# A change to a kernel

A Trainium2 kernel in raw Bass. Each change is traced through the code before it is run; then its result is given, and at the end why.

## The inputs

The reference program's inputs, by name, type and shape:

~~~text
x: float32 [3125, 256]
src: int32 [50000]
dst: int32 [50000]
edge_attr_2: float32 [50000, 2]
edge_type_2: int32 [50000]
L0_gnn_W_forward: float32 [64, 256]
L0_gnn_W_reverse: float32 [64, 256]
L0_gnn_attn_forward: float32 [1, 4, 64]
L0_mix_Wq: float32 [256, 256]
L0_mix_Wkv: float32 [512, 256]
L0_mix_Wproj: float32 [256, 256]
L0_mix_bproj: float32 [256]
L0_ffn_router_w1: float32 [256, 128]
L0_ffn_router_b1: float32 [128]
L0_ffn_router_w2: float32 [128, 6]
L0_ffn_router_b2: float32 [6]
L0_ffn_expert_w1: float32 [6, 256, 256]
L0_ffn_expert_b1: float32 [6, 256]
L0_ffn_expert_w2: float32 [6, 256, 256]
L0_ffn_expert_b2: float32 [6, 256]
L0_ffn_expert_w3: float32 [6, 256, 256]
L0_ffn_expert_b3: float32 [6, 256]
L1_gnn_Wq: float32 [256, 256]
L1_gnn_bq: float32 [256]
L1_gnn_Wk: float32 [256, 256]
L1_gnn_bk: float32 [256]
L1_gnn_Wv: float32 [256, 256]
L1_gnn_bv: float32 [256]
L1_gnn_Wo: float32 [256, 256]
L1_gnn_bo: float32 [256]
L1_mix_W_qkv: float32 [256, 384]
L1_mix_W_out: float32 [128, 256]
L1_mix_b_out: float32 [256]
L1_ffn_attention_mask: float32 [8, 1, 1, 128]
L1_ffn_wr: float32 [256, 1]
L1_ffn_br: float32 [1]
L1_ffn_w1: float32 [256, 1024]
L1_ffn_b1: float32 [1024]
L1_ffn_w2: float32 [1024, 256]
L1_ffn_b2: float32 [256]
L2_gnn_W_rel: float32 [2, 256, 256]
L2_gnn_b_rel: float32 [2, 256]
L2_gnn_W_ih: float32 [1024, 256]
L2_gnn_b_ih: float32 [1024]
L2_gnn_b_hh: float32 [1024]
L2_gnn_W1: float32 [128, 256]
L2_gnn_b1: float32 [128]
L2_gnn_W2: float32 [128, 128]
L2_gnn_b2: float32 [128]
L2_gnn_W3: float32 [256, 128]
L2_gnn_b3: float32 [256]
L2_mix_Wqkv: float32 [256, 768]
L2_mix_Wout: float32 [256, 256]
L2_mix_gamma: float32 [256]
L2_ffn_router_w: float32 [8, 256]
L2_ffn_w1: float32 [8, 256, 256]
L2_ffn_b1: float32 [8, 256]
L2_ffn_w2: float32 [8, 256, 256]
L2_ffn_b2: float32 [8, 256]
L3_gnn_W1: float32 [256, 256]
L3_gnn_a_src1: float32 [4, 64]
L3_gnn_a_dst1: float32 [4, 64]
L3_gnn_b1: float32 [256]
L3_gnn_W2: float32 [256, 256]
L3_gnn_a_src2: float32 [1, 256]
L3_gnn_a_dst2: float32 [1, 256]
L3_gnn_b2: float32 [256]
L3_mix_Wq: float32 [256, 256]
L3_mix_Wk: float32 [256, 256]
L3_mix_Wv: float32 [256, 256]
L3_mix_Wm: float32 [256, 256]
L3_mix_W1: float32 [512, 512]
L3_mix_W2: float32 [512, 256]
L3_mix_g1: float32 [256]
L3_mix_b1: float32 [256]
L3_mix_g2: float32 [256]
L3_mix_b2: float32 [256]
L3_ffn_gate_w: float32 [256, 8]
L3_ffn_gate_b: float32 [8]
L3_ffn_w1: float32 [8, 256, 1024]
L3_ffn_b1: float32 [8, 1024]
L3_ffn_w2: float32 [8, 1024, 256]
L3_ffn_b2: float32 [8, 256]
~~~

## The kernel

This version passes the check below. Parts that the changes do not touch are left out, as marked.

~~~python
from contextlib import ExitStack, contextmanager
import numpy as np
import concourse.bass as bass
from concourse import mybir
F32 = mybir.dt.float32
BF16 = mybir.dt.bfloat16
I32 = mybir.dt.int32
U32 = mybir.dt.uint32
ALU = mybir.AluOpType
ACT = mybir.ActivationFunctionType
X = mybir.AxisListType.X
DVE_ONLY = [mybir.EngineType.DVE]
PE_ONLY = [mybir.EngineType.PE]
ds = bass.ds
P = 128
# ... lines 16 to 28 left out
SB = 8
ST = -(-(E // P + NT) // (2 * SB)) * 2 * SB
# ... lines 31 to 36 left out
        self.eng, self.sem, self.base, self.k = eng, sem, 0, 0
    def __call__(self, ins, meanwhile=None):
# ... lines 39 to 57 left out
class Stage:
    def __init__(self, kit, name):
        self.kit, self.nc, self.name = kit, kit.nc, name
# ... lines 61 to 63 left out
    def sb(self, name, shape, dt=F32):
        return self.ctx.enter_context(self.nc.sbuf_tensor(f"{self.name}_{name}", shape, dt))
    def ps(self, name, shape, dt=F32):
        return self.ctx.enter_context(self.nc.psum_tensor(f"{self.name}_{name}", shape, dt))
    def sem(self, name):
        s = self.nc.alloc_semaphore(f"{self.name}_{name}")
        self.sems.append(s)
        return s
# ... lines 72 to 76 left out
def bcast(ap, n, at):
    shape = list(ap.shape)
    shape.insert(at, n)
    return ap.unsqueeze(at).to_broadcast(shape)
def rank_edges(kit, name, orders, room):
# ... lines 82 to 84 left out
    with Stage(kit, name) as s:
# ... lines 86 to 103 left out
        after = s.sb("after", [P, NT])
# ... lines 105 to 121 left out
        loaded, blanked, blank_set, dve_chain = (s.sem(n) for n in ("loaded", "blanked", "blank_set", "dve_chain"))
        scattered = [s.sem(f"scattered{b}") for b in range(4)]
        cast, hot, histogram, totals, prefix, based, begins = ({} for _ in range(7))
# ... lines 125 to 292 left out
            def _(pool):
                pool.wait_ge(recorded[0], 6)
                pool.wait_ge(blanked, 2 * 16 * (ST // 32))
                scatter_slots(pool, orders[0], scattered, placed[0])
# ... lines 297 to 309 left out
NB = ST // SB
SEQ = 2 * SB + 1
def prepare(kit, name, slots, to, heads, directed):
    nc = kit.nc
    chunks = [(c, min(P, ST - c)) for c in range(0, ST, P)]
    with Stage(kit, name) as s:
# ... lines 316 to 318 left out
        lo = s.sb("lo", [P, ST])
# ... lines 320 to 327 left out
        through = s.sb("through", [1, ST])
# ... lines 329 to 333 left out
        loaded, keyed, copied, rowed, turned, walled, stored, chain = (
            s.sem(n) for n in ("loaded", "keyed", "copied", "rowed", "turned", "walled", "stored", "chain"))
# ... lines 336 to 402 left out
def sum_pass(kit, name, order, row_table, acc):
    nc = kit.nc
    F = row_table.shape[1]
    RING = 4
    TURNS = NB // RING
    buckets = order["buckets"]
    with Stage(kit, name) as s:
# ... lines 410 to 418 stand in the diff
            def _(sp):
                sp.dma_start(index[:], order["rel"]).then_inc(loaded, 16)
                sp.dma_start(lo[:], order["lo"]).then_inc(loaded, 16)
                sp.wait_ge(loaded, 32)
            @block.gpsimd
            def _(pool):
                pool.wait_ge(loaded, 32)
                for n in range(NB):
                    if n >= RING:
                        pool.wait_ge(summed, (n - RING + 1) * SB)
                    for k in range(SB):
                        t = n * SB + k
                        pool.indirect_dma_start(
                            rows[:, n % RING, k, :], None, row_table,
                            bass.IndirectOffsetOnAxis(index[:, t:t + 1].bitcast(U32), 0)).then_inc(gathered[n % RING], 16)
            @block.tensor
            def _(pe):
                with pe.Fori(0, TURNS) as i:
                    for u in range(RING):
                        n = i * RING + u
                        pe.wait_ge(hotted, n + 1)
# ... lines 440 to 458 stand in the diff
                        for k in range(SB):
                            dve.wait_ge(summed, n * SB + (k + 1))
# ... lines 461 to 467 stand in the diff
    W = V + 1
    F = H * W
    M = F + H
    R = SB * H
    KW = D if kind == "dot" else 0
    keyed = kind != "dual"
    RW = row_table.shape[1]
    RWS = RW if kind == "dual" else KW + M
    LAG = 1 if kind == "dot" else 2
    RING = LAG + 2
    UNROLL = 6 if RING == 3 else 4
# ... lines 479 to 485 stand in the diff
    act_heads = {"dual": 3, "dot": 0, "add": 2 if H > 1 else 1}[kind]
    buckets = order["buckets"]
# ... lines 488 to 490 left out
    KEYS = RING * H
    with Stage(kit, name) as s:
        index = s.sb("index", [P, ST], I32)
        lo = s.sb("lo", [P, ST])
        last = s.sb("last", [P, ST])
        rows = s.sb("rows", [P, RING, SB, RWS])
        hot = s.sb("hot", [P, RING, SB, P])
# ... lines 498 to 518 left out
        if keyed:
            lo_rows = s.sb("lo_rows", [P, 2, SB * P], BF16)
            hot_t = s.sb("hot_t", [P, 2, SB * P], F32 if kind == "dot" else BF16)
            lined = [s.sem(f"lined{b}") for b in range(2)]
        if kind == "dot":
            ps_key = s.ps("ps_key", [P, 2, 512])
            asked = s.sb("asked", [P, SB, KW])
            spread = s.sem("spread")
        if kind == "add":
            key_sum = s.sb("key_sum", [P, R])
# ... lines 529 to 545 stand in the diff
            return rhs[:, c % RING] if kind == "dual" else rows[:, c % RING, :, KW:KW + M]
        def parts(c):
            return values(c)[:, :, 0:F].rearrange("p k (h w) -> p k h w", h=H)
# ... lines 549 to 559 left out
        with nc.Block() as block:
            @block.sync
            def _(sp):
                n = 3
                sp.dma_start(index[:], order["other"]).then_inc(loaded, 16)
                sp.dma_start(lo[:], order["lo"]).then_inc(loaded, 16)
# ... lines 566 to 583 left out
            def _(pool):
                pool.wait_ge(loaded, 64 if kind == "dual" else 48)
                for n in range(NB):
                    if n >= RING and kind == "dual":
                        pool.wait_ge(used, n - RING + 1)
                    for k in range(SB):
                        t = n * SB + k
                        if n >= RING and kind != "dual":
                            pool.wait_ge(summed, (n - RING) * SB + k + 1)
                        pool.indirect_dma_start(
                            rows[:, n % RING, k, 0:RW], None, row_table,
                            bass.IndirectOffsetOnAxis(index[:, t:t + 1].bitcast(U32), 0)).then_inc(gathered[n % RING], 16)
            @block.vector
# ... lines 597 to 605 stand in the diff
                        dve.wait_ge(expanded, (n - 1) * (SB // 2 if kind == "dot" else 2))
                    v.tensor_scalar(hot_t[:, c % 2, :], lo_rows[:, c % 2, :], kit.node[:, 0:1], None,
                                    ALU.is_equal).then_inc(columns_hot, 1)
                def score_rows(n, c, ring_turn):
                    g = rows[:, c % RING]
                    out = by_head(score)
                    dve.wait_ge(gathered[c % RING], ring_turn * (16 * SB) + 16 * SB)
                    if kind == "dot":
# ... lines 614 to 616 left out
                        if c >= 1:
                            dve.wait_ge(lowered, n)
                        v.tensor_reduce(out, g[:, :, 0:KW].rearrange("p k (h v) -> p k h v", h=H), X,
                                        ALU.add).then_inc(scored, 1)
                    if kind == "add":
                        dve.wait_ge(expanded, n * 2 + 2)
                        if c >= 1:
                            dve.wait_ge(lowered, n)
                        parts3 = ps_c[:, KEYS:KEYS + 3 * R].rearrange("p (k h three) -> p k h three", h=H, three=3)
                        link(v.tensor_reduce(key_sum[:].rearrange("p (k h) -> p k h", h=H), parts3, X, ALU.add))
                        link(v.tensor_tensor(out, g[:, :, F:M], key_sum[:].rearrange("p (k h) -> p k h", h=H), ALU.add))
                        v.scalar_tensor_tensor(out=score, in0=score, scalar=0.2, in1=score, op0=ALU.mult,
                                               op1=ALU.max).then_inc(scored, 1)
                    if kind == "dual":
                        if c >= 2:
                            dve.wait_ge(weighed_act, n - 1)
# ... lines 633 to 680 left out
                def weigh(n, c):
# ... lines 682 to 685 left out
                    scale = bcast(parts(c)[:, :, act_heads:H, V], V, 3)
# ... lines 687 to 695 left out
                def merge(n, c, r, tiles):
                    for k in tiles:
                        dve.wait_ge(summed, n * SB + (k + 1))
                        if k == 0:
                            dve.wait_ge(rescaled, n + 1)
                        else:
                            dve.wait_ge(merged, n * SB + (k + BANKS))
                        a = acc[:, ds(r[k], 1), :].squeeze(1)
                        v.tensor_tensor(a, ps_sum[:, (c * SB + k) % BANKS, 0:M], a, ALU.add).then_inc(merged, 1)
                def step(n, c, ring_turn, wall_turn):
                    new, old = c < NB, c >= LAG
                    m, d = n - LAG, c - LAG
                    if new:
                        score_rows(n, c, ring_turn)
                    if old:
                        r = nc.values_load_multi_w_load_instructions(
                            buckets[:, ds(m * SB, SB)], engines=DVE_ONLY, min_val=0, max_val=NT - 1,
                            skip_runtime_bounds_check_because="a count of 1 to NT buckets begun, less one")[1]
                        rescale(m, d, r)
# ... lines 715 to 722 stand in the diff
                        weigh(n - 1, c - 1)
                    if new:
                        chain_maxima(n, c)
                    if old:
                        merge(m, d, r, (1, 2))
                    if new:
# ... lines 729 to 737 left out
                    if old:
                        merge(m, d, r, (6, 7) if LAG == 1 and new else (5, 6, 7))
# ... lines 740 to 742 left out
                link(v.memset(chain_wall[:, :, H * SEQ:H * SEQ + 1], -BIG))
                link(v.memset(minus[:], -1.0))
# ... lines 745 to 751 stand in the diff
                links = 5 + {"dual": 2, "add": 2, "dot": 0}[kind]
                steps(lambda count: link.loop(count, UNROLL * links), step)
            @block.tensor
            def _(pe):
# ... lines 756 to 759 left out
                def expand_keys(n, c, r, j):
                    pe.wait_ge(columns_hot, n + 1)
                    if c:
                        pe.wait_ge(scored, n)
                    for k in range(4 * j, 4 * j + 4):
                        ins = nc.tensor.matmul(ps_c[:, KEYS + k * PARTS:KEYS + (k + 1) * PARTS], hot_t[:, c % 2, k * P:(k + 1) * P],
                                               key_rows[:, ds(r[k], 1), :].squeeze(1), start=True, stop=True)
                    ins.then_inc(expanded, 1)
                def expand_pair(n, c, r, j):
                    pe.wait_ge(columns_hot, n + 1)
                    if c or j >= 2:
                        pe.wait_ge(spread, n * (SB // 2) + (j - 1))
                    for k in (2 * j, 2 * j + 1):
                        ins = nc.tensor.matmul(ps_key[:, j % 2, (k % 2) * D:(k % 2 + 1) * D], hot_t[:, c % 2, k * P:(k + 1) * P],
                                               key_rows[:, ds(r[k], 1), :].squeeze(1), start=True, stop=True)
                    ins.then_inc(expanded, 1)
# ... lines 776 to 778 left out
                def stay_busy(count):
                    for _ in range(count):
                        nc.tensor.matmul(ps_idle[:], idle[:, 0:P], idle[:, 0:512], start=True, stop=True)
# ... lines 782 to 799 left out
                def spread_factor(n, c):
                    at_ = (c % RING) * H
                    to = ps_c[:, at_:at_ + H]
                    pe.wait_ge(fell, n + 1)
# ... lines 804 to 814 stand in the diff
                                pe.wait_ge(weighed_act, n + 1)
                            if act_heads < H:
                                pe.wait_ge(weighed_dve, n + 1)
                        pe.wait_ge(merged, n * SB + (k + 1))
                        nc.tensor.matmul(ps_sum[:, (c * SB + k) % BANKS, 0:M], hot[:, c % RING, k, :], values(c)[:, k, :],
                                         start=True, stop=True).then_inc(summed, 1)
                def step(n, c, ring_turn, wall_turn):
                    new, old, more = c < NB, c >= LAG, keyed and c + 1 < NB
                    m, d = n - LAG, c - LAG
                    later = kind == "dot" and c + 2 < NB
                    if more and kind == "dot":
                        r = 4 * [None] + list(key_registers(n + 1, 4, 4))
                    elif more:
                        r = key_registers(n + 1)
# ... lines 829 to 879 stand in the diff
                            expand_pair(n + 2, c + 2, r, j)
                if keyed:
                    r = key_registers(0)
                    for j in range(4 if kind == "dot" else 2):
                        if kind == "dot":
                            expand_pair(0, 0, r, j)
                        else:
                            expand_keys(0, 0, r, j)
                if kind == "dot":
                    r = key_registers(1, 0, 4)
                    for j in (0, 1):
                        expand_pair(1, 1, r, j)
# ... lines 892 to 897 stand in the diff
                        act.wait_ge(used, n)
                    nc.scalar.copy(asked[:, 2 * j:2 * j + 2, :].rearrange("p k w -> p (k w)"),
                                   ps_key[:, j % 2, :]).then_inc(spread, 1)
                def fall_factor(n, c):
                    act.wait_ge(chained, n * 3 + 3)
                    if c:
                        act.wait_ge(factored, n)
                    nc.scalar.activation(factor[:], fall[:], ACT.Exp).then_inc(raised, 1)
                    act.wait_ge(raised, n + 1)
                    nc.scalar.activation(factor[:], factor[:], ACT.Identity, bias=minus[:]).then_inc(fell, 1)
                def weights(n, c):
                    act.wait_ge(lowered, n + 1)
                    if kind == "dual" and c >= RING:
                        act.wait_ge(summed, (n - (RING - 1)) * SB)
                    nc.scalar.activation(parts(c)[:, :, :, V], by_head(shifted[:]), ACT.Exp).then_inc(weighted, 1)
                def weigh(n, c):
# ... lines 914 to 916 left out
                    for k in range(SB):
                        for h in range(act_heads):
                            out = parts(c)[:, k, h, 0:V]
                            src = msg[:, c % 2, k, 0:V] if kind == "dual" else out
                            ins = nc.scalar.activation(out, src, ACT.Copy, scale=parts(c)[:, k, h, V:V + 1])
# ... lines 922 to 939 stand in the diff
                steps(lambda count: act.Fori(0, count), step)
def at(buf, f, c):
# ... lines 942 to 945 left out
def layernorm(kit, name, src, dst, gamma=None, beta=None, add_to=None):
# ... lines 947 to 956 left out
        averaged, centred, squared, spread, rooted, inverted, sent, normed, chain = (
            s.sem(n) for n in ("averaged", "centred", "squared", "spread", "rooted", "inverted", "sent", "normed", "chain"))
# ... lines 959 to 989 left out
            def _(act):
                for c in range(NC):
                    act.wait_ge(centred, c + 1)
                    if c >= 2:
                        act.wait_ge(spread, c - 1)
                    nc.scalar.activation(square[:, c % 2], chunk(dst, c), ACT.Square).then_inc(squared, 1)
                act.wait_ge(spread, NC)
                nc.scalar.activation(root[:], ps_var[0:NC, 0:CW], ACT.Sqrt, bias=kit.eps[0:NC, :]).then_inc(rooted, 1)
# ... lines 998 to 1022 left out
    def __init__(self, w, src, dst, bias=None, func="linear", add=False, blocks=None, scale=1.0,
                 floor=0.0, plus=0.0, other=None):
        self.floor, self.plus, self.other = floor, plus, other
        self.w, self.src, self.dst, self.bias, self.func, self.add = w, src, dst, bias, func, add
        self.ins = sum(x.shape[1] for x in (src if isinstance(src, tuple) else (src,)))
        self.outs = blocks or w.shape[2] // P
        self.scale = scale
# ... lines 1030 to 1032 left out
def layers(kit, name, stack, loads=(), last=None):
# ... lines 1034 to 1038 left out
    with Stage(kit, name) as s:
# ... lines 1040 to 1042 left out
        loaded, made_act, taken_act, made_dve, taken_dve, lowered, raised, chain = (
            s.sem(n) for n in ("loaded", "made_act", "taken_act", "made_dve", "taken_dve", "lowered", "raised", "chain"))
        with nc.Block() as block:
            @block.sync
            def _(sp):
                for to, frm in loads:
                    sp.dma_start(to, frm).then_inc(loaded, 16)
                if loads:
                    sp.wait_ge(loaded, 16 * len(loads))
# ... lines 1052 to 1077 left out
            def _(act):
# ... lines 1079 to 1083 left out
                with act.Fori(0, NC) as c:
                    a = d = e = 0
                    for y in stack:
                        for o in range(y.outs):
                            if not y.dve:
                                act.wait_ge(made_act, c * acts + (a + 1))
                                nc.scalar.activation(y.dst[:, o, :], ps_act[:, a % 4, 0:CW], y.func,
                                                     bias=y.bias[:, o:o + 1] if y.bias is not None else 0.0,
                                                     scale=y.scale).then_inc(taken_act, 1)
                                a += 1
                            else:
                                d += 1
                                if y.func == "elu1":
# ... lines 1097 to 1101 left out
                                    nc.scalar.activation(power[:, e % 2, :], ps_dve[:, (d - 1) % 4, 0:CW], ACT.Relu,
                                                         scale=-1.0).then_inc(lowered, 1)
                                    act.wait_ge(lowered, c * elus + (e + 1))
                                    nc.scalar.activation(power[:, e % 2, :], power[:, e % 2, :], ACT.Exp,
                                                         scale=-1.0).then_inc(raised, 1)
# ... lines 1107 to 1147 left out
def turn_rows(kit, name, rows, dst, add=False, bias=None):
    nc = kit.nc
    W = min(P, rows.shape[2])
# ... lines 1151 to 1202 left out
def rows_of(kit, name, groups, finish, loads=(), sink=None, links=0, setup=None):
# ... lines 1204 to 1210 left out
        ps = [s.ps(f"ps{j}", [P, 2, 512]) for j in range(len(groups))]
        loaded, staged, made, taken, chain, set_up = (
            s.sem(n) for n in ("loaded", "staged", "made", "taken", "chain", "set_up"))
# ... lines 1214 to 1288 left out
def context(kit, name, ksrc, wk, vsrc, wv, halves, out, elu, den=None, col_scale=None, scale=1.0):
# ... lines 1290 to 1293 left out
    with Stage(kit, name) as s:
# ... lines 1295 to 1303 left out
        staged, made, lowered, raised, taken, summed, set_up, chain, ready = (
# ... lines 1305 to 1401 left out
def soft_keys(kit, name, kt, total):
    nc = kit.nc
    halves = kt.shape[1]
    with Stage(kit, name) as s:
        top = s.sb("top", [P, halves])
        neg = s.sb("neg", [P, halves])
        maxed, raised, chain = s.sem("maxed"), s.sem("raised"), s.sem("chain")
        with nc.Block() as block:
            @block.vector
            def _(dve):
                link = Chain(dve, chain)
                link(nc.vector.tensor_reduce(top[:], kt[:, :, 0:N], X, ALU.max))
                nc.vector.tensor_scalar(neg[:], top[:], -1.0, None, ALU.mult).then_inc(maxed, 1)
            @block.scalar
            def _(act):
                act.wait_ge(maxed, 1)
                for h in range(halves):
                    nc.scalar.activation(kt[:, h, 0:N], kt[:, h, 0:N], ACT.Exp, bias=neg[:, h:h + 1],
                                         accum_out=total[:, h:h + 1]).then_inc(raised, 1)
def top_two(kit, name, logits, experts, comb, probs_weight):
    nc = kit.nc
    E_ = experts
    with Stage(kit, name) as s:
# ... lines 1425 to 1431 left out
        ready, raised, chain = s.sem("ready"), s.sem("raised"), s.sem("chain")
        with nc.Block() as block:
            @block.scalar
            def _(act):
                act.wait_ge(ready, 1)
                nc.scalar.activation(p[:], p[:], ACT.Exp).then_inc(raised, 1)
                if not probs_weight:
                    act.wait_ge(ready, 2)
                    nc.scalar.activation(t[:], t[:], ACT.Exp).then_inc(raised, 1)
# ... lines 1441 to 1476 left out
def experts(kit, name, xnt, x, weights, biases, last_bias, comb_t, func, to_scatter=None):
# ... lines 1478 to 1484 left out
    with Stage(kit, name) as s:
# ... lines 1486 to 1493 left out
        with nc.Block() as block:
            @block.gpsimd
            def _(pool):
                if to_scatter:
                    scatter_slots(pool, to_scatter, scattered)
# ... lines 1499 to 1541 left out
            def _(act):
                act.sem_inc(taken, 4)
                with act.Fori(0, NC) as c:
                    for e in range(EX):
                        for l in range(hid):
                            for o in range(HB):
# ... lines 1548 to 1551 left out
                                nc.scalar.activation(hidden[l][:, e % B, o, :], ps_h[:, a % 4, 0:CW], func,
                                                     bias=biases[l][:, e, o:o + 1]).then_inc(taken, 1)
# ... lines 1554 to 1570 left out
        rows = s.sb("rows", [64, 2, D])
        a = s.sb("a", [64, 4])
        ps = s.ps("ps", [P, 4, 4])
        loaded, made, placed = s.sem("loaded"), s.sem("made"), s.sem("placed")
        with nc.Block() as block:
            @block.sync
            def _(sp):
                sp.dma_start(rows[:], w_rows).then_inc(loaded, 16)
                sp.dma_start(a[:], attn_t).then_inc(loaded, 16)
                sp.dma_start(w_pair[:, :, 0:64], kit.dram["L0_w_fwd"]).then_inc(loaded, 16)
                sp.dma_start(w_pair[:, :, 68:132], kit.dram["L0_w_rev"]).then_inc(loaded, 16)
                sp.wait_ge(loaded, 64)
            @block.tensor
            def _(pe):
                pe.wait_ge(loaded, 64)
                for d in range(2):
                    for f in range(2):
                        ins = nc.tensor.matmul(ps[:, 2 * d + f, :], rows[:, d, f * P:(f + 1) * P], a[:], start=True,
                                               stop=True)
                ins.then_inc(made, 1)
            @block.vector
            def _(dve):
                dve.wait_ge(made, 1)
                for d in range(2):
                    nc.vector.tensor_copy(w_pair[:, :, 68 * d + 64:68 * d + 68], ps[:, 2 * d:2 * d + 2, :])
def finish_directed(kit, name, acc, out):
    nc = kit.nc
    H, V = 4, 65
    with Stage(kit, name) as s:
# ... lines 1600 to 1608 left out
        maxed, turned, spread, fallen, raised, chain, all_max = (
# ... lines 1610 to 1633 left out
            def _(pe):
                pe.wait_ge(maxed, 1)
                nc.tensor.transpose(ps_t[0:H, 0:P], top[:], kit.ident[:]).then_inc(turned, 1)
                pe.wait_ge(all_max, 1)
                nc.tensor.matmul(ps_b[:, 0:H], kit.ones[0:H, :], diag[:], start=True, stop=True).then_inc(spread, 1)
            @block.scalar
            def _(act):
                act.wait_ge(fallen, 1)
                nc.scalar.activation(f[:], f[:], ACT.Exp).then_inc(raised, 1)
def finish_softmax(kit, name, acc, heads, width, out, own_score=None, own_dram=None):
    nc = kit.nc
    H, V = heads, width
    with Stage(kit, name) as s:
        z = s.sb("z", [P, NT, H])
        if own_dram is not None:
            own = s.sb("own", [P, NT, H * V])
            new = s.sb("new", [P, NT, H])
            mx = s.sb("mx", [P, NT, H])
            fall = s.sb("fall", [P, 2, NT, H])
        loaded, fallen, raised, chain = (s.sem(n) for n in ("loaded", "fallen", "raised", "chain"))
        with nc.Block() as block:
            @block.sync
            def _(sp):
                if own_dram is not None:
                    sp.dma_start(own[:], own_dram[0:NP, 0:H * V].rearrange("(t p) w -> p t w", p=P)
                                 ).then_inc(loaded, 16)
                    sp.wait_ge(loaded, 16)
            @block.scalar
            def _(act):
                if own_dram is not None:
                    act.wait_ge(fallen, 1)
                    nc.scalar.activation(fall[:], fall[:], ACT.Exp).then_inc(raised, 1)
# ... lines 1666 to 1701 left out
        loaded, cleared, compared, counted, own, chain = (
            s.sem(n) for n in ("loaded", "cleared", "compared", "counted", "own", "chain"))
        with nc.Block() as block:
            @block.sync
            def _(sp):
                sp.dma_start(real[:], kit.dram["node_real"]).then_inc(loaded, 16)
                sp.wait_ge(loaded, 16)
            @block.gpsimd
            def _(pool):
                nc.gpsimd.memset(comb_t, 0.0).then_inc(cleared, 1)
            @block.tensor
            def _(pe):
                for t in range(NT):
                    pe.wait_ge(compared, upto[t])
                    for j, (c, w) in enumerate(banks):
                        ins = nc.tensor.matmul(ps_rank[0:1, j, 0:w], ones_b[:], beaten[:, t % 3, c:c + w],
                                               start=t == 0, stop=t == NT - 1)
                    ins.then_inc(counted, 1)
# ... lines 1720 to 1755 left out
def gates(kit, name, agg, w, bias, hn):
    nc = kit.nc
    with Stage(kit, name) as s:
# ... lines 1759 to 1761 left out
        ps = s.ps("ps", [P, 6, 512])
# ... lines 1763 to 1765 left out
        with nc.Block() as block:
            @block.tensor
            def _(pe):
                with pe.Fori(0, NC) as c:
                    for o in range(6):
                        pe.wait_ge(taken, c * 6 + (o + 1))
                        for f in range(2):
                            ins = nc.tensor.matmul(ps[:, o, 0:CW], w[:, f, o * P:(o + 1) * P],
                                                   agg[:, f, ds(c * CW, CW)], start=f == 0, stop=f == 1)
                        ins.then_inc(made, 1)
            @block.scalar
            def _(act):
                act.sem_inc(taken, 6)
                act.wait_ge(celled, 1)
                with act.Fori(0, NC) as c:
                    for o in range(6):
# ... lines 1782 to 1784 left out
                        nc.scalar.activation(gate[:, o, :], ps[:, o, 0:CW], ACT.Tanh if o in (2, 3) else ACT.Sigmoid,
                                             bias=b[:, o:o + 1]).then_inc(taken, 1)
# ... lines 1787 to 1804 left out
        lowered, raised, divided, chain = (s.sem(n) for n in ("lowered", "raised", "divided", "chain"))
# ... lines 1806 to 1832 left out
            def _(act):
                def one(t, u):
                    act.wait_ge(lowered, t + 1)
                    nc.scalar.activation(e[:, u, :], shifted[:, u, :], ACT.Exp).then_inc(raised, 1)
                with act.Fori(0, PAIRS) as i:
                    one(i * 2, 0)
                    one(i * 2 + 1, 1)
                one(NT - 1, 0)
# ... lines 1841 to 1862 left out
        loaded, ready, raised, chosen, counted, chain = (
            s.sem(n) for n in ("loaded", "ready", "raised", "chosen", "counted", "chain"))
        with nc.Block() as block:
            @block.sync
            def _(sp):
                sp.dma_start(spare[:], kit.dram["node_spare"]).then_inc(loaded, 16)
                sp.dma_start(real[:], kit.dram["node_real"]).then_inc(loaded, 16)
                sp.wait_ge(loaded, 32)
            @block.scalar
            def _(act):
                act.wait_ge(ready, 1)
                nc.scalar.activation(p[:], p[:], ACT.Exp).then_inc(raised, 1)
            @block.tensor
            def _(pe):
                pe.wait_ge(chosen, 1)
                flat = one[:].rearrange("p t e -> p (t e)")
                nc.tensor.matmul(ps_in[:, 0:NT * E_], kit.later[:], flat, start=True, stop=True)
                nc.tensor.matmul(ps_all[:, 0:NT * E_], kit.ones[:], flat, start=True, stop=True).then_inc(counted, 1)
# ... lines 1881 to 1918 left out
def move_rows(kit, name, rows, table, place, scatter, blank=None):
# ... lines 1920 to 1926 left out
            def _(dve):
                nc.vector.memset(zero[:], 0.0).then_inc(cleared, 1)
            @block.sync
            def _(sp):
                sp.wait_ge(cleared, 1)
                if scatter:
                    n = table.shape[0] * D // (P * 2048)
                    for j in range(n):
                        sp.dma_start(table[j * 1024:(j + 1) * 1024, :].rearrange("(p a) d -> p (a d)", p=P),
                                     zero[:]).then_inc(cleaned, 16)
                    sp.wait_ge(cleaned, 16 * n)
# ... lines 1938 to 1960 left out
        rows = s.sb("rows", [P, 2, CAPT, D])
# ... lines 1962 to 1964 left out
        loaded = [s.sem(f"loaded{b}") for b in range(2)]
        stored = [s.sem(f"stored{b}") for b in range(2)]
        turned, copied, made, taken, summed, written = (
            s.sem(n) for n in ("turned", "copied", "made", "taken", "summed", "written"))
# ... lines 1969 to 2053 left out
            def _(dve):
                nc.vector.tensor_tensor(rows, rows, bcast(scale, rows.shape[2], 2), ALU.mult)
def constants(kit, ctx):
    nc = kit.nc
    kit.ident = ctx.enter_context(nc.sbuf_tensor("ident", [P, P], F32))
    kit.iota = ctx.enter_context(nc.sbuf_tensor("iota", [P, P], F32))
    kit.earlier = ctx.enter_context(nc.sbuf_tensor("earlier", [P, P], F32))
    kit.later = ctx.enter_context(nc.sbuf_tensor("later", [P, P], F32))
    kit.tile_no = ctx.enter_context(nc.sbuf_tensor("tile_no", [P, ST], F32))
    kit.ones = ctx.enter_context(nc.sbuf_tensor("ones", [P, P], F32))
    kit.mean = ctx.enter_context(nc.sbuf_tensor("mean", [P, P], F32))
    kit.mean_to = ctx.enter_context(nc.sbuf_tensor("mean_to", [P, NC, NC], F32))
    kit.node = ctx.enter_context(nc.sbuf_tensor("node", [P, 1], F32))
    kit.eps = ctx.enter_context(nc.sbuf_tensor("eps", [P, 1], F32))
    kit.heads = ctx.enter_context(nc.sbuf_tensor("heads", [P, P], F32))
    kit.pick = ctx.enter_context(nc.sbuf_tensor("pick", [P, 8, P], F32))
    with Stage(kit, "constants") as s:
        loaded, filled, cleared = s.sem("loaded"), s.sem("filled"), s.sem("cleared")
        with nc.Block() as block:
            @block.sync
            def _(sp):
                for name, to in (("ident", kit.ident), ("iota", kit.iota), ("earlier", kit.earlier),
                                 ("later", kit.later), ("tile_no", kit.tile_no), ("heads", kit.heads), ("pick", kit.pick), ("node", kit.node)):
                    sp.dma_start(to[:], kit.dram[name]).then_inc(loaded, 16)
                sp.wait_ge(loaded, 16 * 8)
            @block.vector
            def _(dve):
                nc.vector.memset(kit.ones[:], 1.0).then_inc(filled, 1)
                nc.vector.memset(kit.mean[:], 1.0 / D).then_inc(filled, 1)
                nc.vector.memset(kit.eps[:], 1e-5).then_inc(filled, 1)
                nc.vector.memset(kit.mean_to[:], 0.0).then_inc(cleared, 1)
                dve.wait_ge(cleared, 1)
                nc.vector.memset(kit.mean_to[:].rearrange("p a b -> p (a b)")[:, 0:NC * NC:NC + 1], 1.0 / D
                                 ).then_inc(filled, 1)
# ... lines 2088 to 2090 left out
        loaded = s.sem("loaded")
        with nc.Block() as block:
            @block.sync
            def _(sp):
                for to, frm in pairs:
                    sp.dma_start(to, frm).then_inc(loaded, 16)
                sp.wait_ge(loaded, 16 * len(pairs))
# ... lines 2098 to 2102 left out
            def _(dve):
                nc.vector.memset(buf, 0.0)
def add_in(kit, name, x, other, bias=None):
# ... lines 2106 to 2109 left out
            def _(dve):
                for f in range(2):
                    nc.vector.scalar_tensor_tensor(out=x[:, f, :], in0=other[:, f, :],
                                                   scalar=bias[:, f:f + 1] if bias is not None else 0.0,
                                                   in1=x[:, f, :], op0=ALU.add, op1=ALU.add)
# ... lines 2115 to 2119 left out
            def _(dve):
                for f in range(2):
                    nc.vector.tensor_scalar(x[:, f, :], x[:, f, :], gamma[:, f:f + 1], beta[:, f:f + 1], ALU.mult,
                                            ALU.add)
# ... lines 2124 to 2127 left out
        low, raised, chain = s.sem("low"), s.sem("raised"), s.sem("chain")
# ... lines 2129 to 2140 left out
            def _(act):
                for f in range(2):
                    act.wait_ge(low, f + 1)
                    nc.scalar.activation(e[:, f, :], e[:, f, :], ACT.Exp).then_inc(raised, 1)
class Memory:
    def __init__(self, kit):
        self.kit, self.ctx = kit, ExitStack()
    def __enter__(self):
        return self
    def __call__(self, name, shape, dt=F32):
        return self.ctx.enter_context(self.kit.nc.sbuf_tensor(name, shape, dt))[:]
# ... lines 2152 to 2168 left out
        def sink(sp, t, u, extra, sem=None):
# ... lines 2170 to 2177 left out
        rows = m("L0_rows", [P, NT, D])
# ... lines 2179 to 2226 left out
        def sink(sp, t, u, extra, sem=None):
# ... lines 2228 to 2234 left out
        rows = m("L1_rows", [P, NT, D])
# ... lines 2236 to 2314 left out
def attend(kit, name, j, heads, src, order, table, rows):
    nc = kit.nc
    V = D // heads + 1
    F = heads * V
# ... lines 2319 to 2352 left out
        chain = s.sem("chain")
        with nc.Block() as block:
            @block.vector
            def _(dve):
                link = Chain(dve, chain)
                v = nc.vector
                link(v.tensor_copy(parts[0], value))
                link(v.tensor_tensor(left[:], value, parts[0], ALU.subtract))
                link(v.tensor_copy(parts[1], left[:]))
                link(v.tensor_tensor(left[:], left[:], parts[1], ALU.subtract))
                link(v.tensor_copy(parts[2], left[:]))
# ... lines 2364 to 2366 left out
        chain = s.sem("chain")
        with nc.Block() as block:
            @block.vector
            def _(dve):
                link = Chain(dve, chain)
                link(nc.vector.tensor_tensor(out, a, b, ALU.add))
                nc.vector.scalar_tensor_tensor(out=out, in0=out, scalar=0.2, in1=out, op0=ALU.mult, op1=ALU.max)
# ... lines 2374 to 2377 left out
        rows, gb1, gb2 = m("L3_rows", [P, NT, D]), *m.loaded("L3_gb1", "L3_gb2")
# ... lines 2379 to 2401 left out
        back, scale = m("L3_back", [P, NT], U32), m("L3_scale", [P, NT])
# ... lines 2403 to 2413 left out
        rows = m("L3_taken", [P, NT, D])
# ... lines 2415 to 2428 left out
    kit = Kit(nc, dram)
# ... lines 2430 to 2485 left out
    o["iota"] = np.tile(r.astype(np.float32), (P, 1))
# ... lines 2487 to 2587 left out
~~~

## The check

Each version is built for the chip and then run in the instruction-level simulator with its race detector on. The run must end, and the outputs must be finite and agree with the reference within bounds. A version can fail by a data race, a semaphore race, a deadlock, NaN or inf, wrong values, a read of memory that it has not written, or a refusal by the build. The simulator fills memory that was never written with NaN and refuses most reads of bytes that still belong to an earlier tile.

## Change 1, to the kernel above

~~~diff
--- before.py
+++ after.py
@@ -410,9 +410,9 @@
         index = s.sb("index", [P, ST], I32)
         lo = s.sb("lo", [P, ST])
         rows = s.sb("rows", [P, RING, SB, F])
-        hot = s.sb("hot", [P, 2, SB, P])
+        hot = s.sb("hot", [P, RING, SB, P])
         ps_sum = s.ps("ps_sum", [P, 4, 512])
-        loaded, hotted, summed, merged = (s.sem(n) for n in ("loaded", "hotted", "summed", "merged"))
+        loaded, apart, hotted, summed, merged = (s.sem(n) for n in ("loaded", "apart", "hotted", "summed", "merged"))
         gathered = [s.sem(f"gathered{b}") for b in range(RING)]
         with nc.Block() as block:
             @block.sync
@@ -440,19 +440,32 @@
                         pe.wait_ge(gathered[u], i * (16 * SB) + 16 * SB)
                         for k in range(SB):
                             pe.wait_ge(merged, n * SB + (k + 1))
-                            nc.tensor.matmul(ps_sum[:, k % 4, 0:F], hot[:, u % 2, k, :], rows[:, u, k, :],
+                            nc.tensor.matmul(ps_sum[:, k % 4, 0:F], hot[:, u, k, :], rows[:, u, k, :],
                                              start=True, stop=True).then_inc(summed, 1)
-            @block.vector
-            def _(dve):
+            @block.scalar
+            def _(act):
+                act.wait_ge(loaded, 32)
                 def hots(n, u):
-                    nc.vector.tensor_tensor(hot[:, u % 2], bcast(kit.iota[:], SB, 1),
-                                            bcast(lo[:, ds(n * SB, SB)], P, 2), ALU.is_equal).then_inc(hotted, 1)
+                    for k in range(SB):
+                        ins = nc.scalar.activation(hot[:, u, k, :], kit.iota[:], ACT.Abs, scale=-1.0,
+                                                   bias=lo[:, ds(n * SB + k, 1)])
+                    ins.then_inc(apart, 1)
+                    act.wait_ge(apart, n + 1)
+                    nc.scalar.activation(hot[:, u], hot[:, u], ACT.Relu, scale=-1.0,
+                                         bias=kit.ones[:, 0:1]).then_inc(hotted, 1)
+                for u in range(RING):
+                    hots(u, u)
+                with act.Fori(0, TURNS - 1) as i:
+                    for u in range(RING):
+                        act.wait_ge(summed, i * (RING * SB) + (u + 1) * SB)
+                        hots(i * RING + RING + u, u)
+            @block.vector
+            def _(dve):
                 nc.vector.memset(acc[:], 0.0).then_inc(merged, 4)
                 dve.wait_ge(loaded, 32)
                 with dve.Fori(0, TURNS) as i:
                     for u in range(RING):
                         n = i * RING + u
-                        hots(n, u)
                         r = nc.values_load_multi_w_load_instructions(
                             buckets[:, ds(n * SB, SB)], engines=DVE_ONLY, min_val=0, max_val=NT - 1,
                             skip_runtime_bounds_check_because="a count of 1 to NT buckets begun, less one")[1]
@@ -461,7 +474,7 @@
                             dve.wait_ge(merged, n * SB + (k + 4))
                             a = acc[:, ds(r[k], 1), :].squeeze(1)
                             nc.vector.tensor_tensor(a, ps_sum[:, k % 4, 0:F], a, ALU.add).then_inc(merged, 1)
-FILLS = {'dual': 2, 'dot': 2, 'add': 1}
+IDLE = {"dual": (4, 3, 3, 2), "dot": (0, 2, 3, 1), "add": (1, 3, 3, 2)}
 def edge_pass(kit, name, kind, order, row_table, key_rows, heads, width, acc):
     nc = kit.nc
     H, V = heads, width
@@ -479,7 +492,7 @@
     BEGIN = 4
     BANKS = 3 if kind == "dot" else 4
     AHEAD = 2 if kind == "dot" else 1
-    FILL = FILLS[kind]
+    AT_SCORE, AT_ROWS, AT_CHAIN, AT_BACK = IDLE[kind]
     PARTS = 3 * H
     HALF = RW // 2
     assert (NB - BEGIN) % UNROLL == 0 and UNROLL * SB % BANKS == 0
@@ -529,17 +542,16 @@
         ps_sum = s.ps("ps_sum", [P, BANKS, 512])
         ps_a = s.ps("ps_a", [P, 512])
         ps_c = s.ps("ps_c", [P, 512])
-        if FILL:
-            ps_idle = s.ps("ps_idle", [P, 512])
-            idle = kit.pick[:].rearrange("p e n -> p (e n)").bitcast(BF16)
+        ps_idle = s.ps("ps_idle", [P, 512])
+        idle = kit.pick[:].rearrange("p e n -> p (e n)").bitcast(BF16)
         loaded, hotted, columns_hot, expanded, used = (
             s.sem(n) for n in ("loaded", "hotted", "columns_hot", "expanded", "used"))
         scored, turned, maxed, rowed, chained, fell, factored = (
             s.sem(n) for n in ("scored", "turned", "maxed", "rowed", "chained", "fell", "factored"))
         columned, widened, returned, lowered, listed, weighted = (
             s.sem(n) for n in ("columned", "widened", "returned", "lowered", "listed", "weighted"))
-        weighed_act, weighed_dve, summed, merged, rescaled, raised, chain = (
-            s.sem(n) for n in ("weighed_act", "weighed_dve", "summed", "merged", "rescaled", "raised", "chain"))
+        weighed_act, weighed_dve, summed, merged, rescaled, raised, apart, chain = (
+            s.sem(n) for n in ("weighed_act", "weighed_dve", "summed", "merged", "rescaled", "raised", "apart", "chain"))
         gathered = [s.sem(f"gathered{b}") for b in range(RING)]
         walled = [s.sem(f"walled{b}") for b in range(2)]
         def values(c):
@@ -597,9 +609,6 @@
             def _(dve):
                 link = Chain(dve, chain)
                 v = nc.vector
-                def hots(n, c):
-                    v.tensor_tensor(hot[:, c % RING], bcast(kit.iota[:], SB, 1), bcast(lo[:, ds(n * SB, SB)], P, 2),
-                                    ALU.is_equal).then_inc(hotted, 1)
                 def hot_columns(n, c, turn):
                     dve.wait_ge(lined[c % 2], turn * 16 + 16)
                     if c >= 2:
@@ -715,8 +724,6 @@
                         merge(m, d, r, (0,))
                     if new:
                         tile_maxima(n, c, wall_turn)
-                    if c + 1 < NB:
-                        hots(n + 1, c + 1)
                     if keyed and c + AHEAD < NB:
                         hot_columns(n + AHEAD, c + AHEAD, wall_turn + (AHEAD + c % 2) // 2)
                     if LAG == 2 and 1 <= c <= NB:
@@ -745,7 +752,6 @@
                 v.memset(acc[:], 0.0).then_inc(merged, BANKS)
                 dve.wait_ge(loaded, 64 if kind == "dual" else 48)
                 dve.wait_ge(merged, BANKS)
-                hots(0, 0)
                 if keyed:
                     for c in range(AHEAD):
                         hot_columns(c, c, 0)
@@ -804,11 +810,13 @@
                     if c >= LAG:
                         pe.wait_ge(rescaled, n - (LAG - 1))
                     begin = hot[0:1, c % RING, 0, :]
+                    pe.wait_ge(hotted, n + 1)
                     nc.tensor.matmul(to, kit.ones[0:1, :], kit.ones[0:1, 0:H], start=True, stop=False)
                     nc.tensor.matmul(to, begin, factor[:], start=False, stop=True).then_inc(factored, 1)
                 def sums(n, c, tiles):
                     for k in tiles:
                         if k == 0:
+                            pe.wait_ge(hotted, n + 1)
                             pe.wait_ge(listed, n + 1)
                             pe.wait_ge(weighted, n + 1)
                             if act_heads:
@@ -829,51 +837,29 @@
                     def add(*tiles):
                         if old:
                             sums(m, d, tiles)
-                    def expand(*halves_):
-                        for j in halves_:
-                            if more and kind == "add":
-                                expand_keys(n + 1, c + 1, r, j)
-                    stay_busy(FILL)
+                    add(*range(BANKS))
+                    if kind == "dot" and more:
+                        expand_pair(n + 1, c + 1, r, 2)
+                        expand_pair(n + 1, c + 1, r, 3)
+                    stay_busy(AT_SCORE)
                     if new:
                         turn_scores(n, c)
-                    stay_busy(FILL)
-                    add(0, 1)
-                    if kind == "dual":
-                        add(2, 3)
-                    stay_busy(FILL)
+                    stay_busy(AT_ROWS)
                     if new:
                         row_maxima(n, c)
-                    if kind != "dual":
-                        add(2)
-                    else:
-                        add(4)
-                    stay_busy(FILL)
+                    add(BANKS)
+                    stay_busy(AT_CHAIN)
+                    if more and kind == "add":
+                        expand_keys(n + 1, c + 1, r, 0)
+                        expand_keys(n + 1, c + 1, r, 1)
                     if new:
                         column_maxima(n, c)
-                    stay_busy(FILL)
-                    if kind == "dot" and more:
-                        expand_pair(n + 1, c + 1, r, 2)
-                    if kind == "add":
-                        add(3, 4)
-                    if kind == "dual":
-                        add(5, 6)
-                        stay_busy(FILL)
-                    expand(0)
+                    add(BANKS + 1, BANKS + 2)
+                    stay_busy(AT_BACK)
                     if new:
                         turn_back(n, c)
-                    if kind == "dot":
-                        add(3, 4)
-                    if kind != "dual":
-                        add(5)
-                    if new:
                         spread_factor(n, c)
-                    expand(1)
-                    if kind == "dot" and more:
-                        expand_pair(n + 1, c + 1, r, 3)
-                    if kind == "dual":
-                        add(7)
-                    else:
-                        add(6, 7)
+                    add(*range(BANKS + 3, SB))
                     if later:
                         r = key_registers(n + 2, 0, 4)
                         for j in (0, 1):
@@ -892,6 +878,17 @@
                 steps(lambda count: pe.Fori(0, count), step)
             @block.scalar
             def _(act):
+                def hots(n, c):
+                    if c >= RING:
+                        act.wait_ge(summed, (n - RING + 1) * SB)
+                        act.wait_ge(factored, n - RING + 1)
+                    for k in range(SB):
+                        ins = nc.scalar.activation(hot[:, c % RING, k, :], kit.iota[:], ACT.Abs, scale=-1.0,
+                                                   bias=lo[:, ds(n * SB + k, 1)])
+                    ins.then_inc(apart, 1)
+                    act.wait_ge(apart, n + 1)
+                    nc.scalar.activation(hot[:, c % RING], hot[:, c % RING], ACT.Relu, scale=-1.0,
+                                         bias=kit.ones[:, 0:1]).then_inc(hotted, 1)
                 def copy_asked(n, c, j):
                     act.wait_ge(expanded, n * (SB // 2) + (j + 1))
                     if c:
@@ -922,18 +919,16 @@
                     ins.then_inc(weighed_act, 1)
                 def step(n, c, ring_turn, wall_turn):
                     if kind == "dot" and c + 1 < NB:
-                        for j in (0, 1):
+                        for j in range(4):
                             copy_asked(n + 1, c + 1, j)
                     if c < NB:
                         fall_factor(n, c)
-                    if kind == "dot" and c + 1 < NB:
-                        copy_asked(n + 1, c + 1, 2)
-                    if c < NB:
                         weights(n, c)
                         weigh(n, c)
-                    if kind == "dot":
-                        if c + 1 < NB:
-                            copy_asked(n + 1, c + 1, 3)
+                    if c + 1 < NB:
+                        hots(n + 1, c + 1)
+                act.wait_ge(loaded, 64 if kind == "dual" else 48)
+                hots(0, 0)
                 if kind == "dot":
                     for j in range(4):
                         copy_asked(0, 0, j)
~~~

### Trace

1. Hunks in order.
 - `sum_pass`: `hot` grows from 2 to RING=4 slots. A new semaphore `apart` is added. One-hots move from DVE to ACT as Abs then Relu, and PE reads slot `u`.
 - The table `FILLS` becomes `IDLE`, with four filler counts per kind.
 - `edge_pass`: `ps_idle` and `idle` become unconditional, `apart` is added, and DVE `hots` with its two calls is removed.
 - PE: `hotted` waits are added in `spread_factor` and at `k == 0` of `sums`. PE `step` is reordered.
 - ACT: `hots` is added, `copy_asked` j=2,3 move before `fall_factor`, and `hots(n + 1, c + 1)` closes the step.

2. Does the new formula give the same one-hot? Abs gives |lo - iota|, and Relu gives max(0, 1 - that). Both inputs are whole numbers. So 0 becomes 1, and 1 or more becomes 0. A pad value outside 0..127 gives all zeros, as before. The Trainium skill's page on activation LUTs lists abs and relu as filler in every set with a budget of 1 ULP. The values hold.

3. Operands: `kit.iota[:]` and `hot[:, u, k, :]` are both [P,128], in SBUF. The bias `lo[:, ds(n * SB + k, 1)]` is [P,1]. ACT takes a per-partition pointer for the bias. Here its address comes from a register inside the Fori. Outside the two `hots` the printed code has no such bias, and the Trainium skill does not say it is barred. `kit.ones[:, 0:1]` is filled in `constants`. A small doubt about the build stays.

4. Same-engine read after write in `hots`: eight Abs are issued, and the last increments `apart`. `act.wait_ge(apart, n + 1)` then precedes the Relu that reads all eight. The ACT queue is strict FIFO, so the last completion covers the seven before it. `apart` rises once per block: block 0 waits for 1, block 5 for 6. Only ACT raises it. Ordered.

5. Slot reuse in `sum_pass`: blocks 0..3 fill slots 0..3 with no wait. In the loop with i=0, u=0 the wait is summed >= 8 and block 4 is written to slot 0. Its old reader, block 0, ends at summed 8. A middle trip i=2, u=3 waits for 64+32=96 and writes block 15. The old reader is block 11, which ends at 96. The last trip i=TURNS-2, u=3 writes block 4*TURNS-1=NB-1. All NB blocks are made, and every slot is guarded.

6. Can `sum_pass` block? PE waits hotted >= n+1, gathered, and merged >= 8n+k+1. The memset gives merged 4, and DVE needs merged >= 8n+k+4, which is its own previous merge. ACT needs only sums of block n-4. DVE still waits on `summed` before reading PSUM. `lo` has `act.wait_ge(loaded, 32)`. No cycle appears.

7. Slot reuse in `edge_pass`: dot has RING=3, and the others have 4. For dot block 3 the waits are summed >= (3-3+1)*8=8 and factored >= 1, which cover both readers of block 0: the sums and `begin = hot[0:1, ...]`. For block 10 they are summed 64 and factored 8, covering block 7. For kinds with RING=4, block 4 waits for 8 and 1. Unseen lines might hold another reader of `hot`; none printed does.

8. Visibility on PE: the removed DVE `hots` had been ordered through later DVE signals. Both printed readers of `hot` now wait explicitly: `spread_factor(n)` waits hotted n+1 before `begin`, and `sums` waits m+1 at k=0. ACT reads `lo` after `act.wait_ge(loaded, 64 if kind == "dual" else 48)`.

9. Does ACT's trailing `hots(n+1)` deadlock? For dot at ACT step n it needs summed >= 8(n-1), meaning block n-2, summed in PE step n-1. PE step n-1 needs fell n from ACT step n-1, which is earlier. For LAG=2 it needs summed >= 8(n-2), block n-3, also PE step n-1. `hots(n)` for `spread_factor(n)` came in ACT step n-1. No cycle.

10. Dot, key pairs. PE step n starts with sums of m=n-1 in tiles 0,1,2. They need merged 8m+1..8m+3. BANKS=3 and the merges of block m-1 give 8m+3. Their weights come from step n-1. Then `expand_pair(n+1, 2)` waits spread >= 4(n+1)+1, so `copy_asked(n+1, 0)`, whose pair was expanded in PE step n-1. That copy waits used n+1. The line that raises it is left out. If it belongs to the product in DVE `score_rows(n)`, that lies ahead of any need of PE step n.

11. Can ACT hold `copy_asked(n+1, 2)` before `fall_factor(n)`? It needs expanded 4(n+1)+3, from PE's pair 2, which now stands before `turn_scores(n)`. Pair 3 needs spread 4(n+1)+2, from `copy_asked(n+1, 1)`. Neither depends on chained or fell of n. In step 0 the pairs (1,2) and (1,3) wait spread 5 and 6; pairs (1,0),(1,1) come from the prologue. The pairs of n+2 wait spread 4(n+2)-1 and 4(n+2), both now raised early. The chain advances.

12. Remaining dot tiles: `add(3)` needs merged 8m+4, which is merge of tile 0, placed before `tile_maxima`. `add(4, 5)` needs 8m+5 and 8m+6, merges 1,2, right after `chain_maxima(n)`. `column_maxima` and `row_maxima` are issued before it, so DVE can reach those merges. `add(6, 7)` needs merges 3,4, which DVE runs in unseen lines; their sums are already issued. PE sums never come later than before relative to the transposes.

13. LAG=2: m=n-2. Tiles 0..3 need merged 8m+4, given by 4 plus all of block m-1. `weighed_dve` m+1 is raised by DVE `weigh(n-2)` in step n-1. `add(4)` needs merge 0, `add(5, 6)` merges 1,2, and `add(7)` merge 3. All eight tiles run once: 4+1+2+1, and for dot 3+1+2+2. Closed.

14. Kind add: both `expand_keys(n+1)` now stand before `column_maxima`. They write `ps_c`, and the Trainium skill's PSUM page makes any two engines in one bank and quadrant a collision, even at different columns. DVE's key read is closed by `pe.wait_ge(scored, n)` with n+1 inserted. The read of the factors in `rescale(m)` precedes `tile_maxima(n)` on DVE, so the wait in `row_maxima` should cover it, but it is left out. If the row maxima land in `ps_c`, DVE's `chain_maxima` could read beside these writes. The printed lines do not place them there. `columns_hot` n+2 comes from `hot_columns(n+1)`, before `chain_maxima`, so no deadlock.

15. PSUM space: dot has 2+3+1+1+1=8 banks and the others 7 from printed names, unchanged because FILL was never 0. SBUF grows in `sum_pass` by 2*8*128*4=8 KiB per partition; the total cannot be formed. `AT_SCORE`=0 merely empties a range.

16. Weighing: slot reuse, visibility and the wait chains close. What stays open is the bank that `row_maxima` uses under kind add, the register-held bias, and the space in `sum_pass`. The riskiest new access is ACT's overwrite of `hot[:, c % RING]`, closed by `act.wait_ge(summed, (n - RING + 1) * SB)` and the wait on `factored`. The forecast is a pass, with a PSUM bank race as the likeliest alternative.

Verdict before the run: it passes the check (chance of passing: 77 in 100).

### Result

The version failed with a data race.

~~~text
PsumBankConflict: PSUM bank conflict (core 0): DVE READ(L3a_edges_ps_c) and the earlier PE WRITE(L3a_edges_ps_c) both use PSUM bank 5, partitions 0-31, and nothing orders them: the earlier instruction is PE instruction #12200 and engine DVE is only synchronized with PE instructions through #12198.
Prior Instruction I-33529 :  PE Matmult out=[dt.float32@L3a_edges_ps_c_set:[[512, 128], [1, 4]]] in=[dt.float32@L3a_edges_factor_set:[[4, 1], [1, 4]], dt.float32@L3a_edges_hot_set:[[4096, 1], [1, 128]]] start_tensor_calc=False stop_tensor_calc=True tile_size=(32, 128) tile_position=(0, 0)  update:S[L3a_edges_factored]++1
Current Instruction I-31587 : DVE TensorReduce wait:S[L3a_edges_lowered]>=1 out=[dt.float32@L3a_edges_key_sum_set:[[32, 128], [1, 32]]] in=[dt.float32@L3a_edges_ps_c_set+16:[[512, 128], [3, 32], [1, 3]]] op=AluOpType.add axis=AxisListType.X  update:S[L3a_edges_chain]++1
~~~

## Trying a fix

The waiting side is DVE in `score_rows(1, 1)` under kind add: the `TensorReduce` of 32 triples from `ps_c` at offset 16, after `lowered`>=1. The unordered side is PE #12200, the second matmul of `spread_factor(0, 0)`, whose completion raises `factored`. DVE knows PE only through #12198, likely the end of `turn_back`. Before the change `expand(1)` followed `spread_factor`, so `expanded` >= 2n+2 also covered the factor write. The change puts both `expand_keys` calls before `column_maxima`, so that count no longer covers it. From step 2 the sum of tile 7 and its merge restore the order; steps 0 and 1 have no merges. A repair can put factor n-1 before key read n. A wait on `factored` does so and keeps the new PE order.

~~~diff
--- before.py
+++ after.py
@@ -631,4 +631,5 @@
                         dve.wait_ge(expanded, n * 2 + 2)
                         if c >= 1:
+                            dve.wait_ge(factored, n)
                             dve.wait_ge(lowered, n)
                         parts3 = ps_c[:, KEYS:KEYS + 3 * R].rearrange("p (k h three) -> p k h three", h=H, three=3)
~~~

`factored` >= n covers both matmuls of `spread_factor(n-1)` before DVE reads the keys. That PE work needs only chain links, merges and rescales that DVE issued in step n-1, and `fell` and `hotted` from earlier ACT work, so no cycle appears. The next raise of `factored` needs the chain of block n, after this wait. No memory is added. A second conflict over `ps_c` in left-out lines, or wrong values later, remains possible. Chance of passing: 85 in 100.

The patched version passed the check.

The run confirms that the wait on `factored` removes the conflict and that no second fault follows within the check; the patched version was not run on a chip. It cures the fault; the overlap of the key read with the previous factor matmuls, which it rules out, is one that the bank rule forbids anyway. Placing the second `expand_keys` after `spread_factor` should also do (not run). The forecast's "needs only" is too short a list: `expand_keys(n)`, which now stands ahead of that PE work, also waits on `columns_hot` and `scored`. DVE raises both counts in step n-1, so these two add no cycle. The rest leans on left-out bodies such as `turn_back`, so that part is a guess.

## Why change 1 failed

The rule is in the message and in the Trainium skill's PSUM page: two engines in one bank and quadrant must be ordered, even at disjoint columns. Before the change, the second expansion stood below `spread_factor(n, c)`, and PE matmuls complete in order, so its `expanded` increment also vouched for the factor write. That page reports error 1004 and mostly wrong data for colliding reads, so a chip could give that error and wrong values if the two overlap in time (not run).

The trace in hindsight. Step 14 went wrong. It quoted the right rule and named the right bank, then paired DVE's key read only with the key writes, closed by `pe.wait_ge(scored, n)`. It never set that read against another PE writer of the bank, `spread_factor`. Its remaining doubt went to `row_maxima`, which the message does not name and the patched version leaves as it was.

Asking what the last `expanded` increment used to vouch for would have given the answer from the printed diff. The first steps needed their own look: with LAG=2, `old` is false in steps 0 and 1, so no `merge` of tile 7 stands before the key reads of blocks 1 and 2 to supply the order.

Step 16 then named the overwrite of `hot` as the riskiest access and left the key read unlisted. The slot and semaphore counts of steps 5, 7, 9 and 13 hold on recount.

To carry over. When PE instructions are reordered around one that raises a semaphore, list every earlier PE write that the semaphore's waiter relied on, and check each one that moved behind it against all of the waiter's accesses in the same PSUM bank and quadrant, at whatever columns. Each such pair needs some other wait that still orders it.
